# A change to a kernel

A Trainium2 kernel in raw Bass for eight cores. Each change is traced through the code before it is run; then its result is given, and at the end why.

## The inputs

From the reference program:

~~~python
kernel_name = 'mk_early_fusion_d2_tok_img768_r4_0912c6'
~~~

The reference program's inputs, by name, type and shape, before any split over the cores:

~~~text
x: float32 [32, 3, 64, 64]
txt: float32 [32, 77, 192]
L0_tok_W: float32 [192, 768]
L0_tok_b: float32 [192]
L0_attn_qkv_weight: float32 [576, 192]
L0_attn_qkv_bias: float32 [576]
L0_attn_proj_weight: float32 [192, 192]
L0_attn_proj_bias: float32 [192]
L0_ffn_gate_w: float32 [8, 192]
L0_ffn_shared_gate: float32 [2, 768, 192]
L0_ffn_shared_up: float32 [2, 768, 192]
L0_ffn_shared_down: float32 [2, 192, 768]
L0_ffn_routed_gate: float32 [8, 768, 192]
L0_ffn_routed_up: float32 [8, 768, 192]
L0_ffn_routed_down: float32 [8, 192, 768]
L1_attn_W_in: float32 [192, 1548]
L1_attn_conv_w: float32 [4, 1548]
L1_attn_theta_raw: float32 [1, 1, 12, 64, 1]
L1_attn_w_int_raw: float32 [1, 1, 6, 2, 64, 1]
L1_attn_decay_slopes: float32 [12]
L1_attn_score_scale: float32 [12]
L1_attn_score_bias: float32 [12]
L1_attn_phase_scale: float32 [12]
L1_attn_gated_norm_weight: float32 [1536]
L1_attn_W_readout: float32 [12, 128, 384]
L1_attn_W_gate: float32 [192, 1536]
L1_attn_W_out: float32 [2304, 192]
L1_ffn_ln1_g: float32 [192]
L1_ffn_ln1_b: float32 [192]
L1_ffn_qkv_w: float32 [576, 192]
L1_ffn_proj_w: float32 [192, 192]
L1_ffn_proj_b: float32 [192]
L1_ffn_ln2_g: float32 [192]
L1_ffn_ln2_b: float32 [192]
L1_ffn_gate_w: float32 [8, 192]
L1_ffn_gate_b: float32 [8]
L1_ffn_w1: float32 [8, 768, 192]
L1_ffn_b1: float32 [8, 768]
L1_ffn_w2: float32 [8, 192, 768]
L1_ffn_b2: float32 [8, 192]
~~~

## The kernel

This version passes the check below. Parts that the changes do not touch are left out, as marked.

~~~python
from contextlib import ExitStack, contextmanager
import numpy as np
import concourse.bass as bass
from concourse import mybir
F32 = mybir.dt.float32
BF16 = mybir.dt.bfloat16
I32 = mybir.dt.int32
ALU = mybir.AluOpType
ACT = mybir.ActivationFunctionType
X = mybir.AxisListType.X
NCORES = 8
BALL, NP_, NTXT, D = 32, 16, 77, 192
B = BALL // NCORES
L = NP_ + NTXT
T = B * L
TP = 124
TPG = 3
SPG = 4
GT = TP * TPG
G = T // GT
NTILE = T // TP
D1 = D - 128
KP = 768
HEADS, HD = 12, 16
HID, NE = 768, 8
IC = HID // 128
assert GT == SPG * L and G * GT == T and G == 1
class Core:
    def __init__(self, nc, ctx):
        self.nc = nc
        self.cleared = []
        self.stored = nc.alloc_semaphore("stored")
        self.H = self.sb(ctx, "H", [TP, NTILE * D])
        self.x0 = self.sb(ctx, "x0", [128, T])
        self.x1 = self.sb(ctx, "x1", [128, T])
        self.gmax = self.sb(ctx, "gmax", [128, 2])
        self.wmax = self.sb(ctx, "wmax", [128, 2])
        self.ident = self.sb(ctx, "ident", [128, 128])
        self.ones_row = self.sb(ctx, "ones_row", [1, 128])
        self.eps5 = self.sb(ctx, "eps5", [128, 1])
        self.eps6 = self.sb(ctx, "eps6", [128, 1])
        self.eps10 = self.sb(ctx, "eps10", [128, 1])
        self.kbd = self.sb(ctx, "kbd", [128, HEADS // 4, SPG, 4, L])
        self.vo = self.sb(ctx, "vo", [L, SPG, HEADS, HD + 1])
        self.PS = ctx.enter_context(nc.psum_tensor("PS", [128, 8, 512], F32))
    def sb(self, ctx, name, shape, dt=F32):
        return ctx.enter_context(self.nc.sbuf_tensor(name, shape, dt))
    def keep_busy(self, pe, count, bank=7):
        unit = self.ident[:, :].bitcast(BF16)
        for _ in range(count):
            pe.matmul(self.PS[:, bank, 0:256], unit[:, 0:128], unit[:, :], start=True, stop=True)
    def sem(self, ctx, name):
        self.sems.append(self.nc.alloc_semaphore(name))
        return self.sems[-1]
    @contextmanager
    def phase(self, last=False):
        self.sems = []
        with ExitStack() as ctx:
            yield ctx
        if last:
            return
        for sem in self.sems:
            self.nc.gpsimd.sem_clear(sem)
        self.nc.extend_free_semaphores([sem.num for sem in self.cleared])
        self.cleared = self.sems
NTT = 22
TTP = BALL * NTXT // NTT
NPT = BALL * NP_ // 128
NST = NTT + NPT
def rows_of(first, count):
    at = first
    while at < first + count:
        n = min(first + count, (at // TP + 1) * TP) - at
        yield at - first, at % TP, at // TP, n
        at += n
def embed(k, a, loads, mw, aw):
    nc = k.nc
    KC = KP // 128
    with k.phase() as ctx:
        NE_ = BALL * NP_ + D
# ... lines 81 to 87 stand in the diff
        sd, rs, nb = (k.sb(ctx, "em_" + n, [128, NST + NTILE]) for n in ("sd", "rs", "nb"))
        xt = k.sb(ctx, "em_xt", [TP, NTILE, D])
        chunk_in = [k.sem(ctx, f"em_chunk_in{c}") for c in range(KC)]
        text_in = [k.sem(ctx, f"em_text_in{g}") for g in range(4)]
        weight_in = [k.sem(ctx, f"em_weight_in{c}") for c in range(2)]
        fixed_in = k.sem(ctx, "em_fixed_in")
        unit_in = k.sem(ctx, "em_unit_in")
        consts = k.sem(ctx, "em_consts")
        mm = k.sem(ctx, "em_mm")
        ev = k.sem(ctx, "em_ev")
        joined = k.sem(ctx, "em_joined")
        stats = k.sem(ctx, "em_stats")
        aggr = [k.sem(ctx, f"em_aggr{g}") for g in range(6)]
        sd_ready = [k.sem(ctx, f"em_sd_ready{g}") for g in range(6)]
        rs_set = [k.sem(ctx, f"em_rs_set{g}") for g in range(6)]
# ... lines 103 to 109 stand in the diff
        TEXT = (0, 1, 2, 3)
        IMAGE, OWN = 4, 5
# ... lines 112 to 130 stand in the diff
                    text(g)
                    pixels(2 * g)
                    pixels(2 * g + 1)
                sp.dma_start(bp[:, :], a["tok_b"]).then_inc(fixed_in, 16)
                text(TEXT[-1])
                sp.dma_start(k.ident[:, :], a["c_ident"]).then_inc(unit_in, 16)
                for q in range(B):
                    for row, p, t, n in rows_of(q * L + NP_, NTXT):
                        sp.dma_start(k.H[p:p + n, t * D:(t + 1) * D], a["txt"][q, row:row + n, :]).then_inc(joined, 16)
                for c in range(2):
                    sp.dma_start(*aw.loads[c]).then_inc(weight_in[c], 16)
                loads(sp)
# ... lines 143 to 149 stand in the diff
                po.memset(k.kbd[:, :, :, :, :], 0.0)
                for u in range(SPG):
                    po.memset(k.vo[:, u, :, HD:HD + 1], 1.0)
            @block.vector
            def _(v):
                v.memset(k.ones_row[:, :], 1.0).then_inc(consts, 1)
                v.memset(k.eps5[:, :], 1e-5).then_inc(consts, 1)
                v.memset(k.eps6[:, :], 1e-6).then_inc(consts, 1)
# ... lines 158 to 164 stand in the diff
                        v.wait_ge(text_in[g], 16)
                    if g == OWN:
# ... lines 167 to 173 stand in the diff
                    for x in range(lo, hi):
                        v.bn_aggr(mv[0:p, x, :], st[0:p, x, :]).then_inc(aggr[g], 1)
                def scale_of(g):
                    lo, hi, p = groups[g]
                    v.wait_ge(sd_ready[g], 1)
# ... lines 179 to 200 stand in the diff
                spread_of(0)
# ... lines 202 to 224 stand in the diff
                v.tensor_reduce(k.gmax[0:D1, 1:2], k.PS[0:D1, 5, 0:TTP + 128], X, ALU.max)
            @block.tensor
            def _(pe):
                pe.wait_ge(consts, 3)
                for c in range(KC):
                    pe.wait_ge(chunk_in[c], 16)
                    for m in range(NPT):
                        pe.matmul(k.PS[:, m, 0:D], xp[:, c, m * 128:(m + 1) * 128], wp[:, c, :], start=(c == 0), stop=False)
                pe.wait_ge(fixed_in, 16)
# ... lines 234 to 251 stand in the diff
                mw.load_small(act)
                def root(g):
                    lo, hi, p = groups[g]
                    act.wait_ge(aggr[g], hi - lo)
                    act.activation(sd[0:p, lo:hi], mv[0:p, lo:hi, 1], ACT.Sqrt, bias=k.eps5[0:p, :]).then_inc(sd_ready[g], 1)
                def sizes(g):
# ... lines 258 to 274 stand in the diff
                act.preload_act_table_set("natural_log_exp_and_others")
                act.wait_ge(x_turned, 1)
                act.activation(k.x0[:, :], k.PS[:, 6, 0:GT], ACT.Copy)
                act.activation(k.x1[0:D1, :], k.PS[0:D1, 7, 0:GT], ACT.Copy)
class Spread:
    def __init__(self, k, ctx, tag):
        self.st = k.sb(ctx, tag + "st", [TP, NTILE * 6])
        self.mv = k.sb(ctx, tag + "mv", [TP, NTILE * 2])
    def sums(self, v, src, t):
        return v.bn_stats(self.st[:, t * 6:(t + 1) * 6], src[:, t * D:(t + 1) * D])
    def aggregate(self, v, t):
        return v.bn_aggr(self.mv[:, t * 2:t * 2 + 2], self.st[:, t * 6:t * 6 + 6])
class Column:
    def __init__(self, k, ctx, tag, gain):
        self.gain = gain
        self.gb = k.sb(ctx, tag + "gb", [128, 4])
        self.gb_in = k.nc.alloc_semaphore(tag + "gb_in")
    def load(self, sp):
        for n, ap in enumerate(self.gain):
            sp.dma_start(self.gb[0:128, n:n + 1], ap[0:128, :]).then_inc(self.gb_in, 16)
            sp.dma_start(self.gb[0:D1, n + 2:n + 3], ap[128:D, :]).then_inc(self.gb_in, 16)
class Norm:
    def __init__(self, k, ctx, tag, src, xt, keep=None, gain=None, spread=None, column=None, again=False):
        self.k, self.src, self.xt, self.keep, self.gain = k, src, xt, keep, gain
        self.known = spread is not None
        self.spread = spread if self.known else Spread(k, ctx, tag)
        self.st, self.mv = self.spread.st, self.spread.mv
        self.sd = k.sb(ctx, tag + "sd", [TP, NTILE])
        self.rs = k.sb(ctx, tag + "rs", [TP, NTILE])
        self.column = column
        self.again = again
        self.gb = column.gb if column else k.sb(ctx, tag + "gb", [128, 4])
        self.stats = k.sem(ctx, tag + "stats")
        self.aggr = k.sem(ctx, tag + "aggr")
        self.sd_ready = k.sem(ctx, tag + "sd_ready")
        self.rs_ready = k.sem(ctx, tag + "rs_ready")
        self.xt_ready = k.sem(ctx, tag + "xt_ready")
        self.turned = k.sem(ctx, tag + "turned")
        self.gb_in = column.gb_in if column else k.sem(ctx, tag + "gb_in")
        self.x0_ready = k.sem(ctx, tag + "x0_ready")
        self.x1_ready = k.sem(ctx, tag + "x1_ready")
    def load(self, sp):
        if self.gain and not self.column:
            for n, ap in enumerate(self.gain):
                sp.dma_start(self.gb[0:128, n:n + 1], ap[0:128, :]).then_inc(self.gb_in, 16)
                sp.dma_start(self.gb[0:D1, n + 2:n + 3], ap[128:D, :]).then_inc(self.gb_in, 16)
    def vector(self, v, wait=None):
        mv, src = self.mv, self.src
        if not self.known:
            for t in range(NTILE):
                if wait is not None:
                    v.wait_ge(wait, t + 1)
                self.spread.sums(v, src, t).then_inc(self.stats, 1)
            for t in range(NTILE):
                v.wait_ge(self.stats, t + 1)
                self.spread.aggregate(v, t).then_inc(self.aggr, 1)
        v.wait_ge(self.sd_ready, 1)
        v.reciprocal(self.rs[:, :], self.sd[:, :]).then_inc(self.rs_ready, 1)
        v.wait_ge(self.rs_ready, 1)
        for t in range(NTILE):
            dst = self.xt[:, t, :] if self.keep is None else self.keep[:, t * D:(t + 1) * D]
            v.tensor_scalar(dst, src[:, t * D:(t + 1) * D], mv[:, t * 2:t * 2 + 1],
                            self.rs[:, t:t + 1], ALU.subtract, ALU.mult).then_inc(self.xt_ready, 1)
    def tensor(self, pe):
        k = self.k
        for j in range(NTILE):
            pe.wait_ge(self.xt_ready, j + 1)
            pe.transpose(k.PS[:, 0, j * TP:(j + 1) * TP], self.xt[:, j, 0:128], k.ident[0:TP, 0:TP])
            ins = pe.transpose(k.PS[0:D1, 1, j * TP:(j + 1) * TP], self.xt[:, j, 128:D], k.ident[0:TP, 0:TP])
        ins.then_inc(self.turned, 1)
        k.keep_busy(pe, 5)
        self.done(pe)
    def root(self, act):
        if not self.known:
            act.wait_ge(self.aggr, NTILE)
        var = self.mv[:, :].rearrange("p (t s) -> p t s", s=2)[:, :, 1]
        if self.again:
            act.activation(self.sd[:, :], var, ACT.Sqrt, scale=1.0 + 1e-5, bias=self.k.eps10[0:TP, :]).then_inc(self.sd_ready, 1)
            return
        act.activation(self.sd[:, :], var, ACT.Sqrt, bias=self.k.eps5[0:TP, :]).then_inc(self.sd_ready, 1)
    def rows_a(self, act):
# ... lines 356 to 358 left out
        act.wait_ge(self.turned, 1)
        if self.gain:
            act.activation(k.x0[:, :], k.PS[:, 0, 0:GT], ACT.Identity, scale=gb[:, 0:1], bias=gb[:, 1:2]).then_inc(self.x0_ready, 1)
        else:
            act.activation(k.x0[:, :], k.PS[:, 0, 0:GT], ACT.Copy).then_inc(self.x0_ready, 1)
    def rows_b(self, v):
# ... lines 365 to 367 left out
        v.wait_ge(self.turned, 1)
# ... lines 369 to 372 left out
    def done(self, e):
# ... lines 374 to 376 left out
    def __init__(self, k, ctx, tag, w, proj, home=None):
# ... lines 378 to 388 left out
def attention(k, tag, resid, aw, spread, smooth=False, sync_work=None, pool_work=None, twice=None, twice_column=None, setup=None):
# ... lines 390 to 394 left out
    EARLY = 2 * 128
    HALF = 64
    ROWS = (slice(0, HALF), slice(HALF, 128), slice(0, HALF))
    VA = HD + 1
    RING = 4
    with k.phase() as ctx:
# ... lines 401 to 414 left out
        if twice:
            rows = qT[0:TP, 0:2, :].rearrange("p a n -> p (a n)")[:, 0:NTILE * D].rearrange("p (t d) -> p t d", d=D)
            outer = Norm(k, ctx, tag + "no_", k.H, None, keep=resid, spread=spread)
            inner = Norm(k, ctx, tag + "ni_", k.H, rows, gain=twice, spread=spread, column=twice_column, again=True)
        names = ("smooth_ln", "smooth_sum", "smooth_exp", "smooth_cs", "smooth_inv", "smoothed", "x_smoothed",
                 "q_mm", "k_mm", "r_mm", "q_ev", "k_ev_a", "k_ev_v", "v_mm", "v_ev", "s_mm", "q_rest", "mx_ready",
                 "s_free", "p_ready", "p_turned", "pt_ready", "o_mm", "rz_ready", "o_ready", "o_turned", "ot_ready",
                 "y_mm", "y_added", "stats", "rows_set", "ones_set")
        s = {n: k.sem(ctx, tag + n) for n in names}
        SB, KB, RB, TB, TO, OB = (0, 1, 2), 3, 5, (4, 5), 3, (6, 7)
        def after(e, sem, count):
            if count > 0:
                e.wait_ge(s[sem], count)
        def ready(e):
            e.wait_ge(aw.w_in, 16 * (2 if smooth else 4))
        def keys_of(c):
            rows, bank = (ROWS[c], KB) if c < 2 else (slice(HALF, 128), RB)
            return k.PS[rows, bank, 0:GT].rearrange("p (s l) -> p s l", s=SPG)
        def share_of(c, j):
            rows = ROWS[c] if c < 2 else slice(HALF, 128)
# ... lines 435 to 441 left out
        with nc.Block() as block:
# ... lines 443 to 460 left out
            def _(v):
                if inner:
# ... lines 463 to 465 left out
                    inner.done(v)
                if smooth:
# ... lines 468 to 485 left out
                    for part in (slice(0, EARLY), slice(EARLY, WC)):
                        for c, (ww, n) in enumerate(((w0, 128), (w1, D1))):
                            v.tensor_scalar(ww[0:n, part], ww[0:n, part], sm[0:n, 12 + c:13 + c], None, ALU.mult).then_inc(s["smoothed"], 1)
                ready(v)
# ... lines 490 to 496 left out
                def shift(n):
                    h = n % RING
                    v.wait_ge(s["s_mm"], n + 1)
                    v.tensor_reduce(mx[:, h, :], scores_of(n), X, ALU.max).then_inc(s["mx_ready"], 1)
# ... lines 501 to 527 left out
                for j in range(TPG):
# ... lines 529 to 532 left out
                    spread.sums(v, resid, j).then_inc(s["stats"], 1)
                    v.wait_ge(s["stats"], j + 1)
                    spread.aggregate(v, j)
            @block.scalar
            def _(act):
                if inner:
                    inner.root(act)
                    outer.root(act)
                    inner.rows_a(act)
                if smooth:
# ... lines 543 to 549 left out
                    for c, (xx, n) in enumerate(((k.x0, 128), (k.x1, D1))):
                        act.activation(xx[0:n, :], xx[0:n, :], ACT.Copy, scale=sm[0:n, 14 + c:15 + c]).then_inc(s["x_smoothed"], 1)
                if setup:
                    setup_first(act)
                ready(act)
                if not smooth:
                    act.preload_act_table(ACT.Exp)
                def keep_q():
                    act.wait_ge(s["q_mm"], 1)
                    act.activation(qT[:, 0, :], k.PS[:, SB[0], 0:GT], ACT.Copy).then_inc(s["q_ev"], 1)
                def keep_last_q():
                    act.wait_ge(s["r_mm"], 1)
                    act.activation(qT[0:HALF, 2, :], k.PS[0:HALF, RB, 0:GT], ACT.Copy).then_inc(s["q_ev"], 1)
                def keep_k():
                    act.wait_ge(s["k_mm"], 1)
                    for j in range(4):
                        ins = act.activation(kbd[ROWS[0], 0, :, j, :], keys_of(0), ACT.Copy, scale=share_of(0, j))
# ... lines 567 to 571 left out
                def turned_p(n):
                    act.wait_ge(s["p_turned"], n + 1)
                    after(act, "o_mm", n - RING + 1)
                    act.activation(PT[:, n % RING, :, :], k.PS[0:L, TB[n % 2], 0:4 * L].rearrange("p (j l) -> p j l", j=4),
                                   ACT.Copy).then_inc(s["pt_ready"], 1)
                def turned_out(u):
                    act.wait_ge(s["o_turned"], u + 1)
                    act.activation(oT0[:, u * L:(u + 1) * L], k.PS[:, TO, 0:L], ACT.Copy)
                    act.activation(oT1[0:D1, u * L:(u + 1) * L], k.PS[0:D1, TO, L:2 * L], ACT.Copy).then_inc(s["ot_ready"], 1)
# ... lines 581 to 596 left out
            def _(pe):
                if inner:
                    k.keep_busy(pe, 10)
                    inner.tensor(pe)
                else:
                    k.keep_busy(pe, 26)
                ready(pe)
# ... lines 604 to 606 left out
                def block_of(b):
                    wc = slice(b * 128, (b + 1) * 128)
# ... lines 609 to 611 left out
                def values(u):
                    t = slice(u * L, (u + 1) * L)
# ... lines 614 to 628 left out
                def turn(n):
                    after(pe, "pt_ready", n - 1)
                    pe.wait_ge(s["p_ready"], n + 1)
                    for j in range(4):
                        ins = pe.transpose(k.PS[0:L, TB[n % 2], j * L:(j + 1) * L], P[:, n % RING, j, :], k.ident[0:L, 0:L])
                    ins.then_inc(s["p_turned"], 1)
# ... lines 635 to 659 left out
                for n in range(NU):
                    if n + 3 < NU:
                        scores(n + 3)
                    turn(n)
# ... lines 664 to 667 left out
                    if n >= NU - 3:
                        k.keep_busy(pe, 3, SB[0])
                def project(j):
                    pe.wait_ge(s["ot_ready"], ((j + 1) * TP - 1) // L + 1)
                    t = slice(j * TP, (j + 1) * TP)
# ... lines 673 to 677 left out
                k.keep_busy(pe, 3, TB[0])
# ... lines 679 to 684 left out
                k.keep_busy(pe, 10, TB[0])
SLOTS = 3
LOW_AHEAD = 1
class ExpertBuffers:
    def __init__(self, k, ctx, tag, up, down, n_up, gate, gate_b=None):
# ... lines 690 to 723 left out
    def low(self, po, e):
        h = e % SLOTS
        every = slice(0, self.n_up)
# ... lines 727 to 729 left out
        po.tensor_tensor(self.dl[:, h, :], self.fd[:, h, :], self.high(self.fd, h, slice(0, IC * D)), ALU.subtract).then_inc(self.down_low, 1)
def nc_sem(k, name):
    return k.nc.alloc_semaphore(name)
class Router:
    def __init__(self, k, ctx, tag, cw, on_softmax, eb, norm, b2=None, n_cols=NE):
# ... lines 735 to 747 left out
        self.done = 0
# ... lines 749 to 763 left out
    def logits(self, pe):
        k, eb = self.k, self.eb
        pe.wait_ge(eb.gate_in, 16 * eb.n_gate)
        for t in range(NTILE):
            y = k.PS[0:TP, self.BANK, t * NE:(t + 1) * NE]
            c = slice(t * TP, (t + 1) * TP)
            pe.matmul(y, k.x0[:, c], eb.g0[:, :], start=True, stop=False)
            ins = pe.matmul(y, k.x1[0:D1, c], eb.g1[:, :], start=False, stop=True)
            if t < NTILE - 1:
                k.keep_busy(pe, 2, 5)
# ... lines 774 to 785 left out
    def scalar(self, act):
        k, eb = self.k, self.eb
        act.activation(eb.xh[:, :], k.x0[:, :], ACT.Copy).then_inc(self.x_high, 1)
        act.wait_ge(self.norm.x1_ready, 1)
        act.activation(eb.xr[0:D1, :], k.x1[0:D1, :], ACT.Copy).then_inc(self.x_high, 1)
        act.wait_ge(self.l_mm, 1)
        act.activation(self.lg[:, :, :], k.PS[0:TP, self.BANK, 0:NTILE * NE].rearrange("p (t e) -> p t e", e=NE),
                       ACT.Copy).then_inc(self.l_ready, 1)
        act.wait_ge(self.shifted, 1)
        act.activation(self.pr[:, :, :], self.pr[:, :, :], ACT.Exp).then_inc(self.exp_ready, 1)
    def turned_weights(self, act):
        act.wait_ge(self.cw_turned, 1)
        act.activation(self.cwT[:, :], self.k.PS[0:NTILE * NE, self.BANK, 0:TP], ACT.Copy).then_inc(self.cwT_ready, 1)
    def after(self, v, ins):
        self.done += 1
        ins.then_inc(self.step, 1)
        v.wait_ge(self.step, self.done)
    def shift(self, v):
# ... lines 804 to 812 left out
        self.norm.done(v)
# ... lines 814 to 819 left out
        self.after(v, v.tensor_reduce(self.r1[:, 0, :], lg[:, :, :], X, ALU.max))
        v.tensor_tensor(self.pr[:, :, :], lg[:, :, :], self.over(0), ALU.subtract).then_inc(self.shifted, 1)
    def normalise(self, v):
        v.wait_ge(self.exp_ready, 1)
        if self.on_softmax:
            self.after(v, v.tensor_reduce(self.r1[:, 1, :], self.pr[:, :, :], X, ALU.add))
            self.after(v, v.reciprocal(self.r1[:, 2, :], self.r1[:, 1, :]))
            self.after(v, v.tensor_tensor(self.pr[:, :, :], self.pr[:, :, :], self.over(2), ALU.mult))
    def best(self, v, n):
# ... lines 829 to 833 left out
        self.after(v, v.tensor_reduce(self.r1[:, 3, :], src[:, :, :], X, ALU.max))
        self.after(v, v.tensor_tensor(cand[:, :, :], src[:, :, :], self.over(3), ALU.is_equal))
        self.after(v, v.tensor_tensor(cand[:, :, :], cand[:, :, :], self.rank[:, :, :], ALU.mult))
        self.after(v, v.tensor_reduce(self.r1[:, 4, :], cand[:, :, :], X, ALU.max))
        self.after(v, v.tensor_tensor(oh[:, :, :], cand[:, :, :], self.over(4), ALU.is_equal))
    def weights(self, v):
# ... lines 840 to 842 left out
        self.after(v, v.tensor_reduce(r1[:, 5, :], pr[:, :, :], X, ALU.add))
# ... lines 844 to 849 left out
    def add_biases(self, v, t):
        v.wait_ge(self.b_mm, t + 1)
        r = self.k.H[:, t * D:(t + 1) * D]
        v.tensor_tensor(r, self.k.PS[0:TP, self.BANK, 0:D], r, ALU.add).then_inc(self.b_added, 1)
def experts(k, tag, cw, n_exp, eb, gated, on_softmax, src, spread, out=None, gain=None, add_in=False, b1=None, b2=None, sync_more=None,
# ... lines 855 to 858 left out
    NB = 3
# ... lines 860 to 868 left out
    with k.phase(last=out is not None) as ctx:
# ... lines 870 to 872 left out
        hi = k.sb(ctx, tag + "hi", [128, NB, GT], BF16)
        lo = k.sb(ctx, tag + "lo", [128, NB, GT], BF16)
# ... lines 875 to 887 left out
        stats = k.sem(ctx, tag + "stats")
        def after(e, sem, count):
            if count > 0:
                e.wait_ge(sem, count)
        with nc.Block() as block:
            @block.sync
            def _(sp):
# ... lines 895 to 903 left out
                if out is not None:
                    for j in (0, 2):
                        sp.wait_ge(y_added, (n_exp - 1) * TPG + j + 1)
                        sp.dma_start(out[:, j, :], k.H[:, j * D:(j + 1) * D]).then_inc(k.stored, 16)
                    sp.wait_ge(k.stored, 16 * TPG)
            @block.gpsimd
            def _(po):
                if add_in:
                    po.tensor_tensor(k.H[:, :], k.H[:, :], src[:, :], ALU.add).then_inc(added, 1)
# ... lines 913 to 917 left out
            def _(pe):
                def first(e, c):
# ... lines 920 to 931 left out
                    for q in range(NQ):
                        w = slice(q * HID + c * 128, q * HID + (c + 1) * 128)
# ... lines 934 to 941 left out
                def second(e, c):
# ... lines 943 to 947 left out
                    w = slice(c * D, (c + 1) * D)
                    dh = eb.high(fd, h, w)
                    for j in range(TPG):
# ... lines 951 to 953 left out
                        t = slice(j * TP, (j + 1) * TP)
                        pe.matmul(y, hi[:, c % NB, t], dh, start=(c == 0 and j != 1), stop=False)
                        pe.matmul(y, hi[:, c % NB, t], dl[:, h, w], start=False, stop=False)
                        ins = pe.matmul(y, lo[:, c % NB, t], dh, start=False, stop=(c == IC - 1 and j != 0))
# ... lines 958 to 962 left out
                k.keep_busy(pe, 8)
# ... lines 964 to 976 left out
                if out is None:
                    k.keep_busy(pe, 18, GATE[1])
            @block.scalar
            def _(act):
                norm.root(act)
# ... lines 982 to 988 left out
                for e in range(n_exp):
                    for c in range(IC):
# ... lines 991 to 1002 left out
                        act.activation(hi[:, c % NB, :], up_bank(n), ACT.Copy).then_inc(hi_ready, 1)
                if out is None:
                    act.preload_act_table(ACT.Sqrt)
                else:
                    act.wait_ge(y_added, (n_exp - 1) * TPG + 2)
                    act.dma_start(out[:, 1, :], k.H[:, D:2 * D]).then_inc(k.stored, 16)
            @block.vector
            def _(v):
                def add(e, j):
# ... lines 1012 to 1019 left out
                    r = k.H[:, j * D:(j + 1) * D]
# ... lines 1021 to 1024 left out
                for e in range(n_exp):
                    for c in range(IC):
# ... lines 1027 to 1042 left out
                        v.tensor_tensor(lo[:, c % NB, :], up_bank(n), hi[:, c % NB, :], ALU.subtract).then_inc(lo_ready, 1)
                        if e > 0 and 2 <= c < 2 + TPG:
                            add(e - 1, c - 2)
                for j in range(TPG):
                    add(n_exp - 1, j)
                    if out is None and j > 0:
                        v.wait_ge(y_added, (n_exp - 1) * TPG + j)
                        spread.sums(v, k.H, j - 1).then_inc(stats, 1)
                if out is None:
                    v.wait_ge(y_added, n_exp * TPG)
                    spread.sums(v, k.H, TPG - 1).then_inc(stats, 1)
                    for j in range(TPG):
                        v.wait_ge(stats, j + 1)
# ... lines 1056 to 1061 left out
EX = 3 * HH
# ... lines 1063 to 1071 left out
        sb = lambda n, shape: k.sb(ctx, tag + n, shape)
# ... lines 1073 to 1112 left out
def mixer_setup(k, ctx, mw):
    par, hp, tw = mw.par, mw.hp, mw.tw
    s = {n: k.sem(ctx, "mm_" + n) for n in ("par_a", "par_v", "th_v", "tw_a", "par_ready", "tw_ready")}
    def first(act):
        act.wait_ge(mw.small_in, 16 * len(mw.small_loads))
        act.activation(par[:, TH, :], par[:, TH, :], ACT.Exp, scale=-1.0).then_inc(s["par_a"], 1)
        act.activation(par[:, PSA, :], par[:, PSC, :], ACT.Abs).then_inc(s["par_a"], 1)
        act.activation(par[:, STH, :], par[:, PSC, :], ACT.Sign).then_inc(s["par_a"], 1)
        act.activation(hp[:, 3:4], hp[:, 2:3], ACT.Abs).then_inc(s["tw_a"], 1)
# ... lines 1122 to 1152 left out
def memory_mixer(k, tag, mw, spread, sync_work):
# ... lines 1154 to 1156 left out
    with k.phase() as ctx:
        wi0, wi1, wg0, wg1, wr, wo, cwt = mw.wi0, mw.wi1, mw.wg0, mw.wg1, mw.wr, mw.wo, mw.cwt
        par, hp, tw, ones, mean = mw.par, mw.hp, mw.tw, mw.ones, mw.mean
        sb = lambda n, *shape: k.sb(ctx, tag + n, [128, *shape])
# ... lines 1161 to 1176 left out
        norm = Norm(k, ctx, tag + "n_", k.H, yg[0:TP, 0, :, :].rearrange("p a n -> p (a n)")[:, 0:NTILE * D].rearrange("p (t d) -> p t d", d=D),
                    spread=spread)
        gt = k.kbd[:, :, :, :, :].rearrange("p c s j l -> p (c s j l)").rearrange("p (c i n) -> p c i n", c=NKC, i=2)
        names = ("sel_in", "z_mm", "tap_a", "tap_v", "z_taken", "z0_ready", "z_ready", "q_ready", "az_ready", "d_ready",
# ... lines 1181 to 1183 left out
                 "gs_ready", "th_ready", "y_ready", "tile_mm", "h_added", "stats")
        s = {n: k.sem(ctx, tag + n) for n in names}
        ORDER = (1, 2, 3, 4, 5, 0, 6, 7, 8, 9, 10, 11, 12)
        PLACE = {m: i for i, m in enumerate(ORDER)}
# ... lines 1188 to 1193 left out
        EARLY = 4
# ... lines 1195 to 1207 left out
        def after(e, sem, count):
            if count > 0:
                e.wait_ge(s[sem], count)
        def loaded(e):
            e.wait_ge(mw.w_in, 16 * len(mw.loads))
        with nc.Block() as block:
# ... lines 1214 to 1219 left out
            def _(pe):
                k.keep_busy(pe, 10)
                norm.tensor(pe)
                loaded(pe)
                def conv(m):
# ... lines 1225 to 1227 left out
                    if m == 0:
                        for q in range(SPG):
                            wc, t = slice(q * 128, (q + 1) * 128), slice(q * L, (q + 1) * L)
# ... lines 1231 to 1234 left out
                    wc = slice((m + SPG - 1) * 128, (m + SPG) * 128)
                    pe.matmul(conv_out(m), wi0[:, wc], k.x0[:, :], start=True, stop=False)
                    pe.matmul(conv_out(m), wi1[:, wc], k.x1[:, :], start=False, stop=True).then_inc(s["z_mm"], 1)
                def gate(g):
                    after(pe, "g_ready", GBPREV[g] + 1)
                    after(pe, "z_taken", GBTAKEN[g])
                    wc = slice(g * 128, (g + 1) * 128)
# ... lines 1242 to 1267 left out
                def readout(c, q):
# ... lines 1269 to 1275 left out
                    if q == 2:
                        for half in range(2):
                            at = slice(half * EX + 128, half * EX + EX)
                            for part in range(2):
                                for i in range(2):
                                    rows = slice(64 * i, 64 * i + 64)
                                    ins = pe.matmul(k.PS[rows, RO[n % 2] + half, 0:GT], wr[rows, c, part, at],
# ... lines 1283 to 1286 left out
                    for part in range(2):
                        for i in range(2):
                            rows = slice(64 * i, 64 * i + 64)
# ... lines 1290 to 1299 left out
                def out_product(n, j):
# ... lines 1301 to 1304 left out
                    t = slice(j * TP, (j + 1) * TP)
# ... lines 1306 to 1336 left out
                for c in range(NKC):
                    if c + 2 < NKC:
                        spread(c + 2, 0)
                    if c == LAST:
                        early_squares()
                        pe.wait_ge(s["zw_ready"], NKC)
                        k.keep_busy(pe, 16, WB)
# ... lines 1344 to 1351 left out
                k.keep_busy(pe, 8)
# ... lines 1353 to 1360 left out
            def _(act):
                norm.root(act)
# ... lines 1363 to 1365 left out
                def tap(m):
                    act.wait_ge(s["z_mm"], PLACE[m] + 1)
                    act.activation(zdst(m), conv_out(m), ACT.Copy, scale=cwt[:, m, KS - 1:KS]).then_inc(s["tap_a"], 1)
# ... lines 1369 to 1374 left out
                def softplus_start():
# ... lines 1376 to 1378 left out
                    act.activation(sa[:, :], st[:, :], ACT.Abs).then_inc(s["sp_a"], 1)
# ... lines 1380 to 1384 left out
                def size(c):
                    act.wait_ge(s["z_ready"], c + 1)
                    act.activation(dd[:, c, :], zz[:, c, 0, :], ACT.Abs).then_inc(s["az_ready"], 1)
# ... lines 1388 to 1401 left out
                def magnitude(c):
                    act.wait_ge(s["zw_ready"], c + 1)
                    act.activation(zw[:, 1, :], zw[:, 0, :], ACT.Abs).then_inc(s["aw_ready"], 1)
# ... lines 1405 to 1409 left out
                def keep(c, q):
                    n = 3 * c + q
                    act.wait_ge(s["ro_mm"], 2 * n + 2)
                    if q < 2:
                        act.activation((zz, yg)[q][:, c, :, :], read_out(n), ACT.Copy).then_inc(s["kept"], 1)
                        return
                    act.activation(dr[:, c, :, :], read_out(n), ACT.Copy).then_inc(s["kept"], 1)
# ... lines 1417 to 1494 left out
            def _(v):
# ... lines 1496 to 1500 left out
                def taps(m):
                    n = 1 if m == 0 else SPG
                    at = PLACE[m]
                    v.wait_ge(s["tap_a"], at + 1)
                    zs = zdst(m).rearrange("p (s l) -> p s l", s=n)
                    ps = conv_out(m).rearrange("p (s l) -> p s l", s=n)
                    for q in range(1, KS):
                        ins = v.scalar_tensor_tensor(zs[:, :, q:L], ps[:, :, 0:L - q], cwt[:, m, KS - 1 - q:KS - q], zs[:, :, q:L],
                                                     ALU.mult, ALU.add)
                        if q < KS - 1:
                            ins.then_inc(s["tap_v"], 1)
                            v.wait_ge(s["tap_v"], 2 * at + q)
# ... lines 1513 to 1536 left out
                def refine(c):
                    at = c - EARLY
# ... lines 1539 to 1541 left out
                    v.wait_ge(s["late_v"], at + 1)
# ... lines 1543 to 1618 left out
                for j in range(TPG):
                    v.wait_ge(s["tile_mm"], (2, 2, 3)[j])
                    h = k.H[:, j * D:(j + 1) * D]
                    v.scalar_tensor_tensor(h, out_tile(j), rs[0:TP, j:j + 1], h, ALU.mult, ALU.add).then_inc(s["h_added"], 1)
                    v.wait_ge(s["h_added"], j + 1)
                    spread.sums(v, k.H, j).then_inc(s["stats"], 1)
                    v.wait_ge(s["stats"], j + 1)
# ... lines 1626 to 1655 left out
def program(nc, a, out):
    with ExitStack() as ctx:
# ... lines 1658 to 1660 left out
        with ExitStack() as part:
# ... lines 1662 to 1675 left out
            attention(k, "at1_", k.H, aw, spread, smooth=True, sync_work=expert_loads, pool_work=first_low, setup=mw)
            experts(k, "ex1_", cw, NE + 2, eb, True, True, k.H, spread, sync_more=mw.load_part, pool_more=mw.scale,
# ... lines 1678 to 1700 left out
def layout(x):
# ... lines 1702 to 1712 left out
    a["patches"] = x["x"].reshape(BALL, 3, 4, 16, 4, 16).transpose(3, 5, 1, 0, 2, 4).reshape(KP, BALL * NP_)
    a["tokWT"] = x["L0_tok_W"].T
    a["tok_b"] = x["L0_tok_b"].reshape(1, D)
    a["txt"] = x["txt"]
# ... lines 1717 to 1785 left out
def kernel(**inputs):
# ... lines 1787 to 1791 left out
    for core in range(NCORES):
        order = np.roll(np.arange(BALL), -core * B)
        mine = dict(shared)
        own = patches.reshape(KP, BALL, NP_)[:, order].reshape(KP // 128, 128, BALL * NP_)
        mine["emb"] = np.ascontiguousarray(np.concatenate([own, tok_w], axis=2).transpose(1, 0, 2))
        mine["txt"] = np.ascontiguousarray(shared["txt"][order])
# ... lines 1798 to 1802 left out
~~~

## The check

Each version is built for the chip and then run in the instruction-level simulator with its race detector on. The run must end, and the outputs must be finite and agree with the reference within bounds. A version can fail by a data race, a semaphore race, a deadlock, NaN or inf, wrong values, a read of memory that it has not written, or a refusal by the build. The simulator fills memory that was never written with NaN and refuses most reads of bytes that still belong to an earlier tile.

## Change 1, to the kernel above

~~~diff
--- before.py
+++ after.py
@@ -81,7 +81,8 @@
         emb = mw.wr[:, :, :, :].rearrange("p c i n -> p (c i n)")[:, 0:KC * NE_].rearrange("p (c n) -> p c n", c=KC)
         xp, wp = emb[:, :, 0:BALL * NP_], emb[:, :, BALL * NP_:NE_]
         bp = k.sb(ctx, "bp", [1, D])
-        tok = k.sb(ctx, "tok", [128, NST, D])
+        tok = k.sb(ctx, "tok", [TTP, NTT + 4, D])
+        own = k.sb(ctx, "em_own", [128, D])
         mag = k.sb(ctx, "em_mag", [128, NPT, D])
         st = k.sb(ctx, "em_st", [128, NST + NTILE, 6])
         mv = k.sb(ctx, "em_mv", [128, NST + NTILE, 2])
@@ -103,7 +104,8 @@
         rs_ready = [k.sem(ctx, f"em_rs_ready{g}") for g in range(6)]
         normed = [k.sem(ctx, f"em_normed{g}") for g in range(5)]
         halved = k.sem(ctx, "em_halved")
-        am_ready = k.sem(ctx, "em_am_ready")
+        text_top = k.sem(ctx, "em_text_top")
+        image_top = k.sem(ctx, "em_image_top")
         turned = k.sem(ctx, "em_turned")
         xt_ready = k.sem(ctx, "em_xt_ready")
         x_turned = k.sem(ctx, "em_x_turned")
@@ -112,19 +114,19 @@
         edges = (0, 6, 12, 17, NTT)
         groups = tuple((edges[g], edges[g + 1], TTP) for g in TEXT) + ((NTT, NST, 128), (NST, NST + NTILE, TP))
         n_text = len([1 for q in range(B) for _ in rows_of(q * L + NP_, NTXT)])
+        def slot(x):
+            return x + max(g for g in TEXT if edges[g] <= x)
         def row_of(x):
-            return k.H[:, (x - NST) * D:(x - NST + 1) * D] if x >= NST else tok[0:(TTP if x < NTT else 128), x, :]
-        def size_of(g, tiles):
-            if g == IMAGE:
-                return mag[:, tiles, :]
-            return tok[0:TTP, tiles, :]
+            if x >= NST:
+                return k.H[:, (x - NST) * D:(x - NST + 1) * D]
+            return tok[:, slot(x), :] if x < NTT else k.PS[:, x - NTT, 0:D]
         with nc.Block() as block:
             @block.sync
             def _(sp):
                 txt = a["txt"].rearrange("b l d -> (b l) d").rearrange("(p t) d -> p t d", t=NTT)
                 def text(g):
                     at = slice(edges[g], edges[g + 1])
-                    sp.dma_start(tok[0:TTP, at, :], txt[:, at, :]).then_inc(text_in[g], 16)
+                    sp.dma_start(tok[:, slot(edges[g]):slot(edges[g + 1] - 1) + 1, :], txt[:, at, :]).then_inc(text_in[g], 16)
                 def pixels(c):
                     sp.dma_start(emb[:, c, :], a["emb"][:, c, :]).then_inc(chunk_in[c], 16)
                 for g in TEXT[:-1]:
@@ -143,7 +145,7 @@
                 sp.wait_ge(ev, 1)
                 for q in range(B):
                     for row, p, t, n in rows_of(q * L, NP_):
-                        sp.dma_start(k.H[p:p + n, t * D:(t + 1) * D], tok[q * NP_ + row:q * NP_ + row + n, NTT, :]).then_inc(joined, 16)
+                        sp.dma_start(k.H[p:p + n, t * D:(t + 1) * D], own[q * NP_ + row:q * NP_ + row + n, :]).then_inc(joined, 16)
                 sp.wait_ge(joined, 16 * (n_text + B))
             @block.gpsimd
             def _(po):
@@ -158,7 +160,7 @@
                 v.memset(k.x1[D1:128, :], 0.0).then_inc(consts, 1)
                 v.wait_ge(consts, 4)
                 v.memset(k.x1[D1:D1 + 1, :], 1.0)
-                done = {"stats": 0, "halved": 0}
+                done = {"stats": 0}
                 def spread_of(g):
                     lo, hi, p = groups[g]
                     if g in TEXT:
@@ -167,7 +169,7 @@
                         v.wait_ge(joined, 16 * (n_text + B))
                     for x in range(lo, hi):
                         if g == IMAGE:
-                            v.wait_ge(ev, x - lo + 1)
+                            v.wait_ge(mm, x - lo + 1)
                         v.bn_stats(st[0:p, x, :], row_of(x)).then_inc(stats, 1)
                     done["stats"] += hi - lo
                     v.wait_ge(stats, done["stats"])
@@ -179,22 +181,17 @@
                     v.reciprocal(rs[0:p, lo:hi], sd[0:p, lo:hi]).then_inc(rs_set[g], 1)
                     v.wait_ge(rs_set[g], 1)
                     v.scalar_tensor_tensor(nb[0:p, lo:hi], mv[0:p, lo:hi, 0], -1.0, rs[0:p, lo:hi], ALU.mult, ALU.mult).then_inc(rs_ready[g], 1)
-                def largest(g):
-                    lo, hi = (0, NPT) if g == IMAGE else groups[g][0:2]
-                    v.wait_ge(normed[g], hi - lo)
-                    if g in TEXT[1:]:
-                        lo -= 1
-                    while hi - lo > 1:
-                        h = (hi - lo) // 2
-                        top = size_of(g, slice(hi - h, hi))
-                        ins = v.tensor_tensor(top, top, size_of(g, slice(lo, lo + h)), ALU.max)
-                        lo += h
-                        if hi - lo > 1 or g in TEXT[:-1]:
-                            ins.then_inc(halved, 1)
-                            done["halved"] += 1
-                            v.wait_ge(halved, done["halved"])
-                    if g in (TEXT[-1], IMAGE):
-                        ins.then_inc(am_ready, 1)
+                def largest_text(g):
+                    lo, hi = slot(edges[g]) - min(g, 1), slot(edges[g + 1] - 1) + 1
+                    v.wait_ge(normed[g], edges[g + 1] - edges[g])
+                    if g > 0:
+                        v.wait_ge(text_top, g)
+                    v.tensor_reduce(tok[:, hi, :], tok[:, lo:hi, :].rearrange("p t d -> p d t"), X, ALU.max).then_inc(text_top, 1)
+                def largest_image():
+                    v.wait_ge(normed[IMAGE], NPT)
+                    v.tensor_tensor(mag[:, 2:4, :], mag[:, 2:4, :], mag[:, 0:2, :], ALU.max).then_inc(halved, 1)
+                    v.wait_ge(halved, 1)
+                    v.tensor_tensor(mag[:, 3, :], mag[:, 3, :], mag[:, 2, :], ALU.max).then_inc(image_top, 1)
                 def largest_weight(c, n):
                     v.wait_ge(weight_in[c], 16)
                     v.tensor_reduce(k.wmax[0:n, c:c + 1], (aw.w0, aw.w1)[c][0:n, :], X, ALU.max, apply_absolute_value=True)
@@ -202,23 +199,23 @@
                 scale_of(0)
                 spread_of(1)
                 scale_of(1)
-                largest(0)
+                largest_text(0)
                 spread_of(2)
                 scale_of(2)
-                largest(1)
+                largest_text(1)
                 spread_of(3)
                 scale_of(3)
-                largest(2)
+                largest_text(2)
                 spread_of(IMAGE)
                 scale_of(IMAGE)
-                largest(3)
+                largest_text(3)
                 spread_of(OWN)
                 largest_weight(0, 128)
                 scale_of(OWN)
                 for t in range(NTILE):
                     v.tensor_scalar(xt[:, t, :], row_of(NST + t), mv[0:TP, NST + t, 0:1], rs[0:TP, NST + t:NST + t + 1],
                                     ALU.subtract, ALU.mult).then_inc(xt_ready, 1)
-                largest(IMAGE)
+                largest_image()
                 largest_weight(1, D1)
                 v.wait_ge(turned, 1)
                 v.tensor_reduce(k.gmax[:, 0:1], k.PS[:, 4, 0:TTP + 128], X, ALU.max)
@@ -234,18 +231,18 @@
                 for m in range(NPT):
                     pe.matmul(k.PS[:, m, 0:D], k.ones_row[:, :], bp[:, :], start=False, stop=True).then_inc(mm, 1)
                 pe.wait_ge(unit_in, 16)
-                def turn(at, tile, p, c):
-                    pe.wait_ge(am_ready, at + 1)
+                def turn(ready, count, tile, p, c):
+                    pe.wait_ge(ready, count)
                     pe.transpose(k.PS[:, 4, c], tile[:, 0:128], k.ident[0:p, 0:p])
                     return pe.transpose(k.PS[0:D1, 5, c], tile[:, 128:D], k.ident[0:p, 0:p])
-                turn(0, tok[0:TTP, NTT - 1, :], TTP, slice(0, TTP))
+                turn(text_top, len(TEXT), tok[:, slot(NTT - 1) + 1, :], TTP, slice(0, TTP))
                 k.keep_busy(pe, 7, 0)
                 for j in range(NTILE):
                     pe.wait_ge(xt_ready, j + 1)
                     pe.transpose(k.PS[:, 6, j * TP:(j + 1) * TP], xt[:, j, 0:128], k.ident[0:TP, 0:TP])
                     ins = pe.transpose(k.PS[0:D1, 7, j * TP:(j + 1) * TP], xt[:, j, 128:D], k.ident[0:TP, 0:TP])
                 ins.then_inc(x_turned, 1)
-                turn(1, mag[:, NPT - 1, :], 128, slice(TTP, TTP + 128)).then_inc(turned, 1)
+                turn(image_top, 1, mag[:, NPT - 1, :], 128, slice(TTP, TTP + 128)).then_inc(turned, 1)
                 k.keep_busy(pe, 6, 0)
             @block.scalar
             def _(act):
@@ -258,17 +255,17 @@
                     lo, hi, p = groups[g]
                     act.wait_ge(rs_ready[g], 1)
                     for x in range(lo, hi):
-                        at = x - lo if g == IMAGE else x
-                        act.activation(size_of(g, slice(at, at + 1))[:, 0, :], tok[0:p, x, :], ACT.Abs,
+                        act.activation(mag[:, x - lo, :] if g == IMAGE else row_of(x), row_of(x), ACT.Abs,
                                        scale=rs[0:p, x:x + 1], bias=nb[0:p, x:x + 1]).then_inc(normed[g], 1)
                 act.preload_act_table(ACT.Sqrt)
                 act.wait_ge(consts, 3)
-                for g in TEXT:
+                for g in TEXT[:-1]:
                     root(g)
                     sizes(g)
-                for m in range(NPT):
-                    act.wait_ge(mm, m + 1)
-                    act.activation(tok[:, NTT + m, :], k.PS[:, m, 0:D], ACT.Copy).then_inc(ev, 1)
+                root(TEXT[-1])
+                act.wait_ge(mm, 1)
+                act.activation(own[:, :], k.PS[:, 0, 0:D], ACT.Copy).then_inc(ev, 1)
+                sizes(TEXT[-1])
                 root(IMAGE)
                 sizes(IMAGE)
                 root(OWN)
~~~

### Trace

1. The hunks, in order.
   - `tok` becomes `[TTP, NTT + 4, D]` = [112, 26, 192]; `own` [128, 192] is new.
   - `am_ready` is split into `text_top` and `image_top`.
   - `slot`, `row_of` and the text DMA are rewritten. Image tiles are now named `k.PS[:, x - NTT, 0:D]`, banks 0 to 3.
   - The join DMA on sync reads `own`.
   - `spread_of(IMAGE)` waits on `mm` instead of `ev`.
   - `largest` becomes `largest_text` (one `tensor_reduce`) and `largest_image` (two `tensor_tensor`).
   - The vector call list is renamed.
   - `turn` on the tensor engine takes a semaphore and a count; both `keep_busy(pe, ..., 0)` calls stay.
   - ScalarE `sizes` reads `row_of(x)`. Four PSUM copies become one, bank 0 into `own`.

2. Do the slots fit? The edges are 0, 6, 12, 17, 22. `slot` gives 0..5, 7..12, 14..18 and 20..24. The text DMA ranges are 0:6, 7:13, 14:19 and 20:25, with lengths 6, 6, 5, 5, equal to those of `at`. The free slots are 6, 13, 19 and 25, and the last is index 25 of 26. This fits.

3. Is the running maximum complete and written before it is read?
   - g=0 reads 0:6 and writes 6.
   - g=1 has lo = 7-1 = 6, reads 6:13 and writes 13.
   - g=2 reads 13:19 and writes 19.
   - g=3 reads 19:25 and writes 25.
   - `v.wait_ge(text_top, g)` precedes each read of the previous result, so the same-engine read-after-write is covered.
   - `normed[g]` is awaited at 6, 6, 5, 5, which matches one increment per tile in `sizes`.
   - The rearranged input is [112, 192, t] with the reduction over t, and the output is [112, 192]. Partitions come from dim 0 only, as required.
   - PE waits for `text_top` at 4 and transposes `tok[:, slot(21) + 1, :]`, slot 25. Closed.

4. Is the image maximum right? After `normed[IMAGE]` reaches 4, tiles 2 and 3 take the maximum with tiles 0 and 1. After `halved` reaches 1, tile 3 takes the maximum with tile 2. `turn` reads `mag[:, 3, :]` after `image_top` reaches 1. All four tiles are included, and nothing else printed still raises `halved`. Closed by `v.wait_ge(halved, 1)`.

5. Is the join deadlocked or short? Sync waits `ev >= 1`, and ScalarE raises it once from the `own` copy. That copy needs `root(3)` and `mm >= 1`. `mm` comes from matmuls whose printed waits are `consts`, `chunk_in` and `fixed_in`, all loaded without any dependence on ScalarE's copy. The joined rows are 0..63 of tile 0, and `own` has 128 written rows. No cycle appears.

6. Are the PSUM operands legal? `bn_stats` reads one PSUM tensor on VectorE, and `activation` reads PSUM on ScalarE; both engines have PSUM read access. `st[0:128]`, `sd[0:128]` and `mag` have 128 partitions. SBUF growth is 768 bytes per partition from `own`; `tok` keeps 26 tiles. The total cannot be formed from the printed lines.

7. Who touches bank 0 now, and when? Formerly ScalarE copied all four banks to `tok`, and later image work read SBUF. Now, after the product matmuls of `m` = 0, bank 0 has these accesses:
   - PE bias matmul, raising `mm` to 1;
   - VectorE `bn_stats` of x=22, after `mm >= 1`;
   - ScalarE `own` copy, after `mm >= 1`;
   - ScalarE `sizes(IMAGE)` for x=22, after `rs_ready[IMAGE]`;
   - PE `k.keep_busy(pe, 7, 0)`, writing `PS[:, 0, 0:256]`;
   - PE `k.keep_busy(pe, 6, 0)` at the end.

8. Is the `own` copy ordered against `bn_stats` of x=22? ScalarE runs `root(3)`, waits `mm >= 1`, then copies. VectorE runs `scale_of(3)`, which waits for `sd_ready[3]` from `root(3)`, then `largest_text(2)`, which waits `normed[2]`. It then waits `mm >= 1` and reads bank 0. Neither engine waits on the other's bank 0 access, since only sync waits on `ev`. The Trainium skill's PSUM page says that two engines on one bank and quadrant at once collide, reads against reads included. On a usual schedule the copy may finish during the reduction over 6 slots, but no semaphore says so.

9. Is the second bank 0 reader of ScalarE ordered before the first `keep_busy`? The PE side is:
   - `turn(text_top, len(TEXT), ...)` waits `text_top >= 4`;
   - two transposes go to banks 4 and 5;
   - seven matmuls with `start=True` go to bank 0, columns 0:256.

   `text_top` reaches 4 when `largest_text(3)` ends. VectorE orders that after `scale_of(IMAGE)`, and it waits `normed[3] >= 5`.

   The ScalarE side is `sizes(3)` (which raises `normed[3]` to 5), `root(IMAGE)`, then `sizes(IMAGE)`, which waits `rs_ready[IMAGE]` and reads `k.PS[:, 0, 0:D]`. `rs_ready[IMAGE]` is raised by the last instruction of `scale_of(IMAGE)`, immediately before `largest_text(3)` is queued.

   So the chain into PE contains ScalarE's `sizes(3)` and `root(IMAGE)`, and nothing later. After `rs_ready[IMAGE]` two branches run free: ScalarE reads bank 0, and VectorE reduces 6 × 192 elements and releases PE. PE's overwrite of columns 0:192 has no edge from ScalarE's read. It is a write against an unordered read of the same bytes. If the write lands first, image tile 0's magnitudes come from identity products instead of tokens.

10. Does the old form contain this hazard? There, the printed wait in `spread_of(IMAGE)` took `ev` to 4, so all four PSUM copies were done before `largest(3)` released the transposes. The change removed those waits, and `keep_busy(pe, 7, 0)` kept its target. This confirms that the wait which protected bank 0 went with the removed block.

11. Remaining places. The last `k.keep_busy(pe, 6, 0)` follows `image_top`, which follows `normed[IMAGE] >= 4`, so `sizes(IMAGE)` is finished. The own-tile transposes into banks 6 and 7 touch no image bank. Banks 1 to 3 are read by `bn_stats`, then by ScalarE after `rs_ready[IMAGE]`, which is ordered. Bank 0's `bn_stats` against the first `keep_busy` is ordered by `stats` and the VectorE queue through `text_top`.

12. Weighing. Arithmetic, slots and counts hold. Two bank 0 pairs lack an order: the ScalarE copy with VectorE `bn_stats` (a possible collision of reads), and ScalarE's `sizes(IMAGE)` read with PE's `keep_busy` write. The second is a plain read-write conflict on the same bytes, and no schedule supplies an edge. The read pair would be met first in time. Both are the same kind of failure, so the forecast is that the race detector reports a data race on PSUM bank 0. Wrong values could follow if the write really overtook the read.

Verdict before the run: it fails with a data race (chance of passing: 5 in 100).

### Result

The version failed with a data race.

~~~text
PsumBankConflict: PSUM bank conflict (core 0): DVE READ(PS) and the earlier Activation READ(PS) both use PSUM bank 0, partitions 0-31, and nothing orders them: the earlier instruction is Activation instruction #23 and engine DVE is only synchronized with Activation instructions through #22.
Prior Instruction I-318 : ACT Activation wait:S[em_mm]>=1 out=[dt.float32@em_own_set:[[192, 128], [1, 192]]] in=[dt.float32@PS_set:[[4096, 128], [1, 192]], 0, 1, 0] func=ActivationFunctionType.Copy  update:S[em_ev]++1
Current Instruction I-172 : DVE BNStats wait:S[em_mm]>=1 out=[dt.float32@em_st_set+132:[[174, 128], [1, 6]]] in=[dt.float32@PS_set:[[4096, 128], [1, 192]]]  update:S[em_stats]++1
~~~

## Trying a fix

Step 8 found this pair: Activation #23, I-318, is the `own` copy of bank 0, and DVE I-172 is `bn_stats` of x=22; both wait only for `em_mm`. Step 9's pair, `sizes(IMAGE)` against `keep_busy(pe, 7, 0)`, is mended too.

~~~diff
--- before.py
+++ after.py
@@ -171,4 +171,6 @@
                         if g == IMAGE:
                             v.wait_ge(mm, x - lo + 1)
+                            if x == lo:
+                                v.wait_ge(ev, 1)
                         v.bn_stats(st[0:p, x, :], row_of(x)).then_inc(stats, 1)
                     done["stats"] += hi - lo
@@ -237,5 +239,5 @@
                     return pe.transpose(k.PS[0:D1, 5, c], tile[:, 128:D], k.ident[0:p, 0:p])
                 turn(text_top, len(TEXT), tok[:, slot(NTT - 1) + 1, :], TTP, slice(0, TTP))
-                k.keep_busy(pe, 7, 0)
+                k.keep_busy(pe, 7)
                 for j in range(NTILE):
                     pe.wait_ge(xt_ready, j + 1)
~~~

VectorE now reads bank 0 only after the `own` copy, which needs nothing that VectorE does later, so no cycle forms. The seven filler matmuls go to bank 7, whose next writers are transposes on the same queue and whose printed reader waits for `x_turned`. The last `keep_busy` already follows `normed[IMAGE]` at 4. No memory or semaphore is added. What remains is a second fault in left-out lines, which seems unlikely. Chance of passing: 90 in 100.

The patched version passed the check.

The run confirms that the patched version passes, though it was not run on a chip. `v.wait_ge(ev, 1)` cures the reported pair and keeps the change. It gives up the overlap of the `own` copy with `bn_stats` of all four image tiles, since the later tiles queue behind the first. The `k.keep_busy(pe, 7)` hunk was not run alone, so its need rests on the code. The printed lines show no further place.

## Why change 1 failed

The rule comes from the message and the Trainium skill's PSUM page: two engines may not use one bank and quadrant at once, reads included. In the passing kernel VectorE waited on `ev` and read the SBUF copy in `tok`, so its `bn_stats` did not touch that bank.

A run on a chip could go wrong if the reads overlap: the page gives `PSUM_COLLISION`, status 1004 and wrong data (this kernel not run on one).

The trace in hindsight. Step 8 decided it, and its reasoning holds.

Step 10 is right about the old form: all four PSUM copies were done before `largest(3)` released the transposes. The lost wait that its close names does not by itself account for the step 9 pair: `sizes(IMAGE)` now reads bank 0 after the point of that wait, where the old one read `tok`, so restoring the wait alone would leave that pair.

The slot, count and growth numbers recount correctly. The result settles the read pair. Step 9's `keep_busy` pair was not reported by a run; the patched version lacks it, since those matmuls go to bank 7 before the transposes there on the same queue.

To carry over. When a change makes a second engine read a PSUM bank in place instead of an SBUF copy, list every access to that bank and quadrant and require that each two accesses from different engines are ordered, for example by semaphores, directly or through a chain, two reads included; a shared wait on the producer orders neither reader against the other.
